# A change to a kernel

A Trainium2 kernel in Tile. Each change is traced through the code before it is run; then its result is given, and at the end why.

## The kernel

This version passes the check below.

~~~python
from contextlib import ExitStack
import concourse.bass as bass
import concourse.tile as tile
from concourse import mybir
from concourse._compat import with_exitstack
from concourse.masks import make_identity
F32 = mybir.dt.float32
BF16 = mybir.dt.bfloat16
F16 = mybir.dt.float16
I32 = mybir.dt.int32
AF = mybir.ActivationFunctionType
OP = mybir.AluOpType
AX = mybir.AxisListType
P = 128
ALPHA = 0.2
EPS = 1e-5
TILES = 35
GT = 5
PITCH = 36
CHUNK = 12
RUN = 64
KC = 4
def bcast(ap, parts=P):
    return bass.AP(tensor=ap.tensor, offset=ap.offset, ap=[[0, parts], *[list(x) for x in ap.ap]])
@with_exitstack
def kernel_body(ctx: ExitStack, tc: tile.TileContext, x, src, dst, w_heads, b_heads, a_heads,
                        g_heads, beta_heads, w_out, b_out, a_out, g_out, beta_out, router, w1, b1, w2, b2,
                        out):
    nc = tc.nc
    N, F = x.shape
    E = src.shape[0]
    H, D = b_heads.shape
    HD = H * D
    R1 = HD + H
    R2 = F + 1
    NE = w1.shape[0]
    KF = F // P
    KH = HD // P
    NB = -(-N // P)
    LAST = N - (NB - 1) * P
    EP = P - 1
    W = CHUNK * KC
    SEGS = -(-E // (EP * W))
    EC = SEGS * W
    REST = E - (EP - 1) * EC
    assert 3 * W <= REST <= EC
    CAP = TILES * P
    PIT = PITCH * P
    SLOTS = NB * PIT + E + RUN
    assert 2 * NB <= P and RUN <= (PITCH - TILES) * P
    CB = 7
    assert NB % CB == 0
    tiles = [TILES] * NB
    mean_tiles = (E - N) * LAST // N + LAST
    tiles[NB - 1] = min(TILES, -(-(mean_tiles + 256) // (P * GT)) * GT)
    RBL = 3
    NCH = -(-NB // RBL)
    ZROW = NB * P
    dram = ctx.enter_context(tc.tile_pool(name="dram", bufs=1, space=bass.MemoryType.DRAM))
    srt = dram.tile([2 * SLOTS, 1], F16, name="srt")
    srow = dram.tile([NB * PIT], BF16, name="srow")
    tab1 = dram.tile([NB * P + 1, R1], F32, name="tab1")
    ssrc1 = dram.tile([NB * P, H], F32, name="ssrc1")
    tab2 = dram.tile([NB * P + 1, R2], F32, name="tab2")
    const = ctx.enter_context(tc.tile_pool(name="const", bufs=1))
    banks = {}
    def psum_of(stage, es, **bufs):
        assert sum(bufs.values()) <= 8
        banks["pool"] = es.enter_context(tc.tile_pool(name=f"psum_{stage}", bufs=1, space=bass.MemoryType.PSUM))
        banks["bufs"] = bufs
    def bank(tag, name):
        return banks["pool"].tile([P, 512], F32, tag=tag, name=name, bufs=banks["bufs"][tag])
    ident = const.tile([P, P], F32, name="ident")
    make_identity(nc, ident)
    iota_n = const.tile([P, P], F32, name="iota_n")
    nc.gpsimd.iota(iota_n, pattern=[[1, P]], base=0, channel_multiplier=0, allow_small_or_imprecise_dtypes=True)
    iota_p = const.tile([P, 1], F32, name="iota_p")
    nc.gpsimd.iota(iota_p, pattern=[[0, 1]], base=0, channel_multiplier=1, allow_small_or_imprecise_dtypes=True)
    iota_e = const.tile([P, NE], F32, name="iota_e")
    nc.gpsimd.iota(iota_e, pattern=[[1, NE]], base=0, channel_multiplier=0, allow_small_or_imprecise_dtypes=True)
    zero = const.tile([1, R1], F32, name="zero")
    nc.vector.memset(zero, 0.0)
    nc.sync.dma_start(tab1[ZROW:, :], zero)
    nc.sync.dma_start(tab2[ZROW:, :], zero[:, :R2])
    dst_idx = [const.tile([P, RBL * PITCH], I32, name=f"dst_idx{c}") for c in range(NCH)]
    sloc = [const.tile([P, RBL * PITCH], F32, name=f"sloc{c}") for c in range(NCH)]
    over_i = const.tile([1, 1], I32, name="over_i")
    good = const.tile([P, 1], F32, name="good")
    s1 = const.tile([P, NB, H], F32, name="s1")
    s2 = const.tile([P, NB, 1], F32, name="s2")
    sel1 = const.tile([P, NB, 3, H], BF16, name="sel1")
    sel2 = const.tile([P, NB, 3, 1], BF16, name="sel2")
    def pieces(pool, to, of, k):
        left = pool.tile([P, NB, k], F32, name=f"left{k}")
        nc.vector.tensor_copy(to[:, :, 0, :], of)
        nc.vector.tensor_sub(left, of, to[:, :, 0, :])
        nc.vector.tensor_copy(to[:, :, 1, :], left)
        nc.vector.tensor_sub(left, left, to[:, :, 1, :])
        nc.vector.tensor_copy(to[:, :, 2, :], left)
    mid = ctx.enter_context(tc.tile_pool(name="mid_c", bufs=1))
    C2 = F + 2
    sort = ExitStack()
    psum_of("sort", sort, up=1, pos=1, run=1, pt=1, ph=2, pk=2)
    sp = sort.enter_context(tc.tile_pool(name="sort", bufs=1))
    sw = sort.enter_context(tc.tile_pool(name="sort_w", bufs=2))
    src_i = sp.tile([EP, EC], I32, name="src_i")
    dst_i = sp.tile([EP, EC], I32, name="dst_i")
    dig = sp.tile([EP, EC], F16, name="dig")
    kept = sp.tile([EP, 2, EC], F16, name="kept")
    tmp = sp.tile([EP, EC], I32, name="tmp")
    tmp2 = sp.tile([EP, EC], I32, name="tmp2")
    def load_edges(engine, to, of, lo, hi):
        rows = of[:(EP - 1) * EC].rearrange("(p c) -> p c", c=EC)
        for r0, r1 in ((0, P - 16), (P - 16, EP - 1)):
            engine.dma_start(to[r0:r1, lo:hi], rows[r0:r1, lo:hi])
        hi = min(hi, REST)
        engine.dma_start(to[EP - 1:, lo:hi], of[(EP - 1) * EC + lo:(EP - 1) * EC + hi].rearrange("(p c) -> p c", p=1))
    def blocks_of(lo, hi):
        nc.vector.tensor_single_scalar(tmp[:, lo:hi], src_i[:, lo:hi], 7, op=OP.logical_shift_right)
        nc.scalar.copy(dig[:, lo:hi], tmp[:, lo:hi])
    def numbers_kept():
        nc.vector.tensor_scalar(tmp, src_i, P - 1, 3, op0=OP.bitwise_and, op1=OP.logical_shift_left)
        nc.vector.tensor_single_scalar(tmp2, dst_i, 10, op=OP.logical_shift_right)
        nc.vector.scalar_tensor_tensor(kept[:, 0, :], tmp, 8.0, tmp2, op0=OP.add, op1=OP.add)
        nc.vector.tensor_single_scalar(tmp, dst_i, 1023, op=OP.bitwise_and)
        nc.scalar.copy(kept[:, 1, :], tmp)
    block_no = sp.tile([EP, NB, KC], F16, name="block_no")
    place_no = sp.tile([EP, RUN, KC], F16, name="place_no")
    before = sp.tile([P, P], F16, name="before")
    eye = sp.tile([P, P], F16, name="eye")
    ones = sp.tile([P, P], F32, name="ones")
    none = sp.tile([P, NB * PITCH], F16, name="none")
    whats = [sp.tile([EP, CHUNK, P, KC], F16, name=f"what{i}") for i in range(2)]
    B2 = 2 * NB
    start = sp.tile([P, 1], F32, name="start")
    count = sp.tile([P, SEGS * KC], F16, name="count")
    end = sp.tile([P, 1 + SEGS * KC], F32, name="end")
    left = sp.tile([EP, EC], F16, name="left")
    seg = [{} for _ in range(SEGS)]
    def by_column(of, g):
        return of[:, g * W:(g + 1) * W].rearrange("p (j k) -> p j k", k=KC)
    def over(of, n):
        return of[:, :, None, :].to_broadcast([EP, CHUNK, n, KC])
    def each(of, n):
        return of[:, None, :, :].to_broadcast([EP, CHUNK, n, KC])
    def lefts(g0, g1):
        cols = slice(g0 * W, g1 * W)
        digs = dig[:, cols].rearrange("p (s j k) -> p s j k", j=CHUNK, k=KC)
        to = left[:, cols].rearrange("p (s j k) -> p s j k", j=CHUNK, k=KC)
        nc.vector.memset(left[:, cols], 0.0)
        for d in range(1, CHUNK):
            same = sw.tile([EP, 10, CHUNK - 1, KC], F16, name="same")[:, :g1 - g0, d - 1:, :]
            nc.vector.tensor_tensor(same, digs[:, :, d:, :], digs[:, :, :CHUNK - d, :], op=OP.is_equal)
            nc.vector.tensor_add(to[:, :, d:, :], to[:, :, d:, :], same)
    def rows_of_blocks(g):
        here = seg[g]["here"] = sw.tile([EP, CHUNK, NB, KC], F16, name="here", bufs=5)
        nc.vector.tensor_tensor(here, over(by_column(dig, g), NB), each(block_no, NB), op=OP.is_equal)
    def counts_before(g):
        here = seg[g]["here"]
        up_ps = bank("up", "up_ps")
        for j in range(CHUNK):
            nc.tensor.matmul(up_ps[:, :NB * KC], before[:EP, :], here[:, j].rearrange("p b k -> p (b k)"),
                             start=(j == 0), stop=(j == CHUNK - 1))
        up = seg[g]["up"] = sw.tile([P, NB, KC], F16, name="up", bufs=3)
        nc.scalar.copy(up.rearrange("p b k -> p (b k)"), up_ps[:, :NB * KC])
        for i in range(2):
            nc.sync.dma_start(count[i * NB:(i + 1) * NB, g * KC:(g + 1) * KC], up[EP:, :, :])
    def places_before(g):
        mine = seg[g]["mine"] = sw.tile([EP, CHUNK, NB, KC], F16, name="mine", bufs=3)
        nc.vector.tensor_mul(mine, seg[g]["here"], each(seg[g]["up"][:EP], NB))
    def places(g):
        mine = seg[g]["mine"]
        pos = seg[g]["pos"] = bank("pos", "pos")
        for b in range(NB):
            nc.tensor.matmul(pos[:, :W], eye[:EP, :], mine[:, :, b, :], start=(b == 0), stop=(b == NB - 1))
    def both_sides(g):
        place = sw.tile([EP, W], F16, name="place")
        nc.vector.tensor_add(place, seg[g]["pos"][:EP, :W], left[:, g * W:(g + 1) * W])
        slot = seg[g]["slot"] = sw.tile([EP, CHUNK, RUN, KC], F16, name="slot")
        nc.vector.tensor_tensor(slot, over(place.rearrange("p (j k) -> p j k", k=KC), RUN), each(place_no, RUN),
                                op=OP.is_equal)
        for i in range(2):
            nc.vector.tensor_mul(whats[g % 2][:, :, i * NB:(i + 1) * NB, :], seg[g]["here"],
                                 over(by_column(kept[:, i], g), NB))
        c0 = g * KC
        nc.vector.tensor_tensor_scan(end[:B2, 1 + c0:1 + c0 + KC], count[:B2, c0:c0 + KC], count[:B2, c0:c0 + KC],
                                     initial=end[:B2, c0:c0 + 1], op0=OP.add, op1=OP.max)
        to = seg[g]["to"] = sw.tile([P, KC], I32, name="to")
        nc.vector.tensor_copy(to[:B2], end[:B2, c0:c0 + KC])
    def append(g):
        run_ps = bank("run", "run_ps")
        for k in range(KC):
            for j in range(CHUNK):
                nc.tensor.matmul(run_ps[:, k * RUN:(k + 1) * RUN], whats[g % 2][:, j, :, k], seg[g]["slot"][:, j, :, k],
                                 start=(j == 0), stop=(j == CHUNK - 1))
        run = sw.tile([P, KC, RUN], F16, name="run", bufs=3)
        nc.scalar.copy(run[:B2].rearrange("p k r -> p (k r)"), run_ps[:B2, :KC * RUN])
        for k in range(KC):
            nc.gpsimd.indirect_dma_start(
                out=srt, out_offset=bass.IndirectOffsetOnAxis(ap=seg[g]["to"][:B2, k:k + 1], axis=0),
                in_=run[:B2, k, :], in_offset=None)
        seg[g] = None
    C1 = HD + 2 * H
    wt = sp.tile([P, KF, C1], F32, name="wt")
    bias = sp.tile([P, C1], F32, name="bias")
    a_s = [sp.tile([P, H, D], F32, name=f"a_{i}") for i in range(2)]
    chunks = {}
    blocks = {}
    def feature_weights():
        pr = sp.tile([P, H, D], F32, name="pr")
        for i in range(2):
            to = slice(HD + i * H, HD + (i + 1) * H)
            for of in [wt[:, k, :] for k in range(KF)] + [bias]:
                nc.vector.tensor_mul(pr, of[:, :HD].rearrange("p (h d) -> p h d", h=H), a_s[i])
                nc.vector.tensor_reduce(of[:, to], pr, axis=AX.X, op=OP.add)
    def load_x(c):
        xc = sw.tile([P, CB, F], F32, name="xc", bufs=3)
        c0 = c * CB
        full = min(CB, N // P - c0)
        if full < CB:
            nc.vector.memset(xc[:, full, :], 0.0)
            nc.sync.dma_start(xc[:LAST, full, :], x[(NB - 1) * P:, :])
        nc.sync.dma_start(xc[:, :full, :], x[c0 * P:(c0 + full) * P, :].rearrange("(b p) f -> p b f", p=P))
        chunks[c] = {"x": xc}
    def spread(c):
        st = sw.tile([P, CB, nc.vector.BN_STATS_DIM], F32, name="st")
        mv = chunks[c]["mv"] = sw.tile([P, CB, 2], F32, name="mv")
        for i in range(CB):
            nc.vector.bn_stats(st[:, i, :], chunks[c]["x"][:, i, :])
            nc.vector.bn_aggr(mv[:, i, :], st[:, i, :])
        rstd = chunks[c]["rstd"] = sw.tile([P, CB], F32, name="rstd")
        nc.vector.tensor_scalar_add(rstd, mv[:, :, 1], EPS)
        nc.scalar.activation(rstd, rstd, AF.Sqrt)
    def scales(c):
        rstd = chunks[c]["rstd"]
        nc.vector.reciprocal(rstd, rstd)
        shift = chunks[c]["shift"] = sw.tile([P, CB], F32, name="shift")
        nc.vector.scalar_tensor_tensor(shift, chunks[c]["mv"][:, :, 0], -1.0, rstd, op0=OP.mult, op1=OP.mult)
    def normed_x(b):
        c, i = chunks[b // CB], b % CB
        xn = blocks[b] = sw.tile([P, F], F32, name="xn", bufs=3)
        nc.scalar.activation(xn, c["x"][:, i, :], AF.Identity, scale=c["rstd"][:, i:i + 1], bias=c["shift"][:, i:i + 1])
    def turned_x(b):
        pt = bank("pt", "pt")
        for k in range(KF):
            nc.tensor.transpose(pt[:, k * P:(k + 1) * P], blocks[b][:, k * P:(k + 1) * P], ident)
        blocks[b] = pt
    def turned_copy(b):
        xt = sw.tile([P, KF, P], F32, name="xt", bufs=3)
        nc.scalar.copy(xt.rearrange("p k n -> p (k n)"), blocks[b][:, :F])
        blocks[b] = xt
    def products(b):
        ph = bank("ph", "ph")
        pk = bank("pk", "pk")
        for to, cols in ((ph, slice(0, HD)), (pk[:, :2 * H], slice(HD, C1))):
            for k in range(KF):
                nc.tensor.matmul(to, blocks[b][:, k, :], wt[:, k, cols], start=(k == 0), stop=(k == KF - 1))
        blocks[b] = ph, pk
    def table_rows(b):
        ph, pk = blocks.pop(b)
        row = sw.tile([P, C1], F32, name="row", bufs=3)
        nc.vector.tensor_add(row[:, HD:], pk[:, :2 * H], bias[:, HD:])
        nc.vector.tensor_add(row[:, :HD], ph, bias[:, :HD])
        nc.scalar.copy(s1[:, b, :], row[:, R1:])
        nc.sync.dma_start(tab1[b * P:(b + 1) * P, :], row[:, :R1])
    def tick(n):
        for stage, behind in ((table_rows, 4), (products, 3), (turned_copy, 2), (turned_x, 1), (normed_x, 0)):
            if 0 <= n - behind < NB:
                stage(n - behind)
        if (n + 3) % CB == 0 and n + 3 < NB:
            spread((n + 3) // CB)
        if (n + 1) % CB == 0 and n + 1 < NB:
            scales((n + 1) // CB)
            if (n + 1) // CB + 2 < NB // CB:
                load_x((n + 1) // CB + 2)
    gam = mid.tile([P, KH], F32, name="gam")
    bet = mid.tile([P, KH], F32, name="bet")
    wo = mid.tile([P, KH, C2], F32, name="wo")
    bo = mid.tile([P, C2], F32, name="bo")
    ao = sp.tile([P, 2, F], F32, name="ao")
    ones_m = sp.tile([P, P], F32, name="ones_m")
    def load_middle():
        with nc.allow_non_contiguous_dma(reason="a column of 128 features"):
            nc.sync.dma_start(gam, g_heads.rearrange("h d -> (h d)").rearrange("(k p) -> p k", p=P))
            nc.sync.dma_start(bet, beta_heads.rearrange("h d -> (h d)").rearrange("(k p) -> p k", p=P))
        nc.sync.dma_start(wo[:, :, :F], w_out.rearrange("(k p) n -> p k n", p=P))
        nc.sync.dma_start(bo[:, :F], bcast(b_out))
        nc.sync.dma_start(ao, bcast(a_out.rearrange("(s f) -> s f", s=2)))
    def middle_weights():
        pr = sp.tile([P, F], F32, name="pr_m")
        for i in range(2):
            for of in [wo[:, k, :] for k in range(KH)] + [bo]:
                nc.vector.scalar_tensor_tensor(pr, of[:, :F], 1.0, ao[:, 1 - i, :], op0=OP.mult, op1=OP.mult,
                                               accum_out=of[:, F + i:F + i + 1])
        pw = bank("ph", "pw")
        for k in range(KH):
            nc.tensor.matmul(pw[:, :C2], ones_m, wo[:, k, :], start=(k == 0), stop=(k == KH - 1))
        nc.vector.tensor_sub(bo, bo, pw[:, :C2])
    with tc.manual_schedule():
        load_edges(nc.sync, src_i, src, 0, 3 * W)
        nc.vector.memset(src_i[:, REST:], NB * P)
        nc.vector.memset(dst_i[:, REST:], 0)
        load_edges(nc.sync, src_i, src, 3 * W, EC)
        load_edges(nc.scalar, dst_i, dst, 0, EC)
        nc.scalar.dma_start(wt[:, :, :HD], w_heads.rearrange("(k p) n -> p k n", p=P))
        nc.scalar.dma_start(bias[:, :HD], bcast(b_heads.rearrange("h d -> (h d)")))
        for i, part in enumerate((a_heads[:, D:], a_heads[:, :D])):
            nc.scalar.dma_start(a_s[i], bcast(part))
        for c in range(2):
            load_x(c)
        nc.gpsimd.iota(block_no, pattern=[[1, NB], [0, KC]], base=0, channel_multiplier=0,
                       allow_small_or_imprecise_dtypes=True)
        nc.gpsimd.iota(place_no, pattern=[[1, RUN], [0, KC]], base=0, channel_multiplier=0,
                       allow_small_or_imprecise_dtypes=True)
        nc.gpsimd.memset(none, 0.0)
        for what in whats:
            nc.gpsimd.memset(what[:, :, 2 * NB:, :], 0.0)
        for i in range(2):
            nc.sync.dma_start(srt[i * SLOTS:i * SLOTS + NB * PIT, :].rearrange("(p c) k -> p (c k)", p=P), none)
        nc.vector.tensor_scalar(before, iota_n, iota_p, None, op0=OP.is_gt)
        nc.vector.tensor_copy(eye, ident)
        nc.vector.memset(ones, 1.0)
        nc.vector.memset(ones_m, 1.0)
        nc.vector.tensor_single_scalar(start, iota_p, float(NB), op=OP.is_ge)
        nc.vector.tensor_scalar_mul(start, start, float(SLOTS - NB * PIT))
        nc.vector.scalar_tensor_tensor(start, iota_p, float(PIT), start, op0=OP.mult, op1=OP.add)
        nc.vector.tensor_copy(end[:, :1], start)
        blocks_of(0, 3 * W)
        stages = [(both_sides, 1), (append, 0), (places_before, 3), (places, 2), (rows_of_blocks, 5), (counts_before, 4)]
        FIRST = -5
        ticks = list(range(-3, NB + 4))
        todo = {FIRST + 1: [lambda: blocks_of(3 * W, EC), numbers_kept, lambda: lefts(0, 4)], FIRST + 2: [feature_weights],
                1: [lambda: lefts(4, 14)], 4: [load_middle], 7: [lambda: lefts(14, 24)], 15: [lambda: lefts(24, SEGS)],
                20: [middle_weights]}
        spent = 0
        for t in range(FIRST, SEGS):
            for n, (stage, ahead) in enumerate(stages):
                if 0 <= t + ahead < SEGS:
                    stage(t + ahead)
                if n in (1, 5):
                    due = len(ticks) * (2 * (t + 1) + (n + 3) // 4) // (2 * SEGS)
                    if spent < min(due, len(ticks)):
                        tick(ticks[spent])
                        spent += 1
            for of in todo.pop(t, []):
                of()
        assert spent == len(ticks) and not todo
        most = sp.tile([P, 2], F32, name="most")
        nc.vector.tensor_reduce(most[:NB, :1], count[:NB], axis=AX.X, op=OP.max)
        nc.vector.tensor_single_scalar(most[:NB, :1], most[:NB, :1], float(RUN), op=OP.is_gt)
        nc.vector.tensor_sub(most[:NB, 1:], end[:NB, SEGS * KC:], start[:NB])
        room = sp.tile([P, 1], F32, name="room")
        nc.vector.tensor_single_scalar(room, iota_p, float(NB - 1), op=OP.is_ge)
        nc.vector.tensor_scalar(room, room, float((tiles[NB - 1] - TILES) * P), float(CAP), op0=OP.mult, op1=OP.add)
        nc.vector.tensor_tensor(most[:NB, 1:], most[:NB, 1:], room[:NB], op=OP.is_gt)
        over_ps = bank("pos", "over_ps")
        nc.tensor.matmul(over_ps[:, :2], ones[:NB, :], most[:NB, :], start=True, stop=True)
        nc.vector.tensor_reduce(good, over_ps[:, :2], axis=AX.X, op=OP.max)
        nc.vector.tensor_scalar_min(good, good, 1.0)
        nc.vector.tensor_copy(over_i, good[:1, :])
        nc.vector.tensor_scalar(good, good, -1.0, 1.0, op0=OP.mult, op1=OP.add)
        pieces(sp, sel1, s1, H)
        nc.sync.dma_start(ssrc1.rearrange("(b p) h -> p b h", p=P), s1)
    sort.close()
    def read_back(pool, c):
        n = min(RBL, NB - c * RBL) * PITCH
        t0 = c * RBL * PIT
        got = pool.tile([P, 2, P], F16, name="got", bufs=2)
        for i in range(2):
            nc.sync.dma_start(got[:n, i, :], srt[i * SLOTS + t0:i * SLOTS + t0 + n * P, :].rearrange(
                "(t p) k -> t (p k)", p=P))
        yield
        num = pool.tile([P, P], I32, name="num")
        nc.vector.tensor_scalar_mul(num[:n], got[:n, 0, :], good[:n])
        own = pool.tile([P, P], I32, name="own")
        nc.vector.tensor_single_scalar(own[:n], num[:n], 3, op=OP.logical_shift_right)
        lf = pool.tile([P, P], F32, name="lf")
        nc.vector.tensor_scalar_add(lf[:n], own[:n], -1.0)
        nc.vector.tensor_single_scalar(num[:n], num[:n], 7, op=OP.bitwise_and)
        df = pool.tile([P, P], F32, name="df")
        nc.vector.scalar_tensor_tensor(df[:n], num[:n], 1024.0, got[:n, 1, :], op0=OP.mult, op1=OP.add)
        void = pool.tile([P, P], F32, name="void")
        nc.vector.tensor_single_scalar(void[:n], lf[:n], 0.0, op=OP.is_lt)
        nc.vector.scalar_tensor_tensor(df[:n], void[:n], float(2 * ZROW), df[:n], op0=OP.mult, op1=OP.add)
        nc.vector.tensor_scalar_min(df[:n], df[:n], float(ZROW))
        lb = pool.tile([P, P], BF16, name="lb", bufs=2)
        nc.vector.tensor_copy(lb[:n], lf[:n])
        pe = bank("mid", "pe")
        nc.tensor.transpose(pe[:, :n], df[:n, :], ident[:n, :n])
        nc.tensor.transpose(pe[:, P:P + n], lf[:n, :], ident[:n, :n])
        yield
        nc.sync.dma_start(srow[t0:t0 + n * P].rearrange("(t p) -> t p", p=P), lb[:n])
        nc.vector.tensor_copy(dst_idx[c][:, :n], pe[:, :n])
        nc.vector.tensor_copy(sloc[c][:, :n], pe[:, P:P + n])
    def edge_weights(pool, ee, sc):
        lr = pool.tile(list(sc.shape), F32, name="lr", bufs=2)
        nc.vector.scalar_tensor_tensor(lr, sc, ALPHA, sc, op0=OP.mult, op1=OP.max)
        nc.scalar.activation(ee, lr, AF.Exp, scale=-1.0)
    def edges(es, layer, table, sel, k, width, block_done, more=None):
        row = width + k
        GB = 6 if k > 1 else 8
        RB = 6
        eb = es.enter_context(tc.tile_pool(name=f"edge_b{layer}", bufs=1))
        if k > 1:
            iota_ps = bank("iota", "iota_ps")
            nc.vector.tensor_copy(iota_ps[:, :P], iota_n)
        groups = [(b, g) for b in range(NB) for g in range(tiles[b] // GT)]
        now = [{} for _ in groups]
        accs = {}
        def tile_of(n, name, shape, bufs, dtype=F32):
            now[n][name] = eb.tile(shape, dtype, name=name, bufs=bufs)
            return now[n][name]
        def where(n):
            b, g = groups[n]
            return b, b // RBL, (b % RBL) * PITCH + g * GT
        def sources(n):
            b, g = groups[n]
            r0 = b * PIT + g * GT * P
            nc.sync.dma_start(tile_of(n, "rb", [P, GT * P], RB, BF16), bcast(srow[r0:r0 + GT * P]))
        def gather(n):
            b, c, t0 = where(n)
            gt = tile_of(n, "gt", [P, GT, row], GB)
            for j in range(GT):
                nc.gpsimd.indirect_dma_start(
                    out=gt[:, j, :], out_offset=None, in_=table,
                    in_offset=bass.IndirectOffsetOnAxis(ap=dst_idx[c][:, t0 + j:t0 + j + 1], axis=0))
        def one_hot(n):
            nc.vector.tensor_scalar(tile_of(n, "ot", [P, GT * P], 3, BF16), now[n]["rb"], iota_p, None, op0=OP.is_equal)
        def source_sums(n):
            ot = now[n]["ot"]
            ps = now[n]["ps"] = bank("ps", "ps")
            for j in range(GT):
                nc.tensor.matmul(ps[:, j * 3 * k:(j + 1) * 3 * k], ot[:, j * P:(j + 1) * P],
                                 sel[:, groups[n][0]].rearrange("p t k -> p (t k)"), start=True, stop=True)
        def weigh(n):
            ssum = eb.tile([P, GT, k], F32, name="ssum", bufs=2)
            nc.vector.tensor_reduce(ssum, now[n]["ps"][:, :GT * 3 * k].rearrange("p (j t k) -> p j k t", j=GT, t=3),
                                    axis=AX.X, op=OP.add)
            nc.vector.tensor_add(ssum, ssum, now[n]["gt"][:, :, width:])
            if k > 1:
                ee = now[n]["ee"] = bank("ee", "ee")[:, :GT * k].rearrange("p (j k) -> p j k", j=GT)
            else:
                ee = tile_of(n, "ee", [P, GT, k], 3)
            edge_weights(eb, ee, ssum)
        def messages(n):
            b, c, t0 = where(n)
            gt, ee = now[n]["gt"], now[n]["ee"]
            hot = tile_of(n, "hot", [P, GT, P], 3)
            sl = sloc[c][:, t0:t0 + GT]
            if k > 1:
                nc.vector.tensor_tensor(hot, iota_ps[:, None, :P].to_broadcast([P, GT, P]),
                                        sl[:, :, None].to_broadcast([P, GT, P]), op=OP.is_equal)
                msg = tile_of(n, "msg", [P, GT, width], 3)
                nc.vector.tensor_mul(msg.rearrange("p j (h d) -> p j h d", h=k),
                                     gt[:, :, :width].rearrange("p j (h d) -> p j h d", h=k),
                                     ee[:, :, :, None].to_broadcast([P, GT, k, width // k]))
            else:
                now[n]["msg"] = gt
                for j in range(GT):
                    nc.vector.tensor_scalar(hot[:, j, :], iota_n, sl[:, j:j + 1], ee[:, j, :],
                                            op0=OP.is_equal, op1=OP.mult)
        def add(n):
            b, g = groups[n]
            last = tiles[b] // GT - 1
            if g == 0:
                accs[b] = bank("acc", "acc")
            for j in range(GT):
                nc.tensor.matmul(accs[b][:, :width], now[n]["hot"][:, j, :], now[n]["msg"][:, j, :width],
                                 start=(g == 0 and j == 0), stop=(g == last and j == GT - 1))
            now[n] = None
            return b if g == last else None
        stages = [(weigh, 2), (messages, 1), (source_sums, 4), (add, 0), (one_hot, 5), (sources, 5 + RB), (gather, GB)]
        running = []
        t = -5 - RB
        with tc.manual_schedule():
            if layer == 1:
                for _ in read_back(eb, 0):
                    pass
                running.append((t, read_back(eb, 1)))
            while t < len(groups) or running or (more and more(len(groups))):
                if layer == 1 and 0 <= t < len(groups) and t % (RBL * TILES // GT) == 0:
                    c = groups[t][0] // RBL + 2
                    if c < NCH:
                        running.append((t, read_back(eb, c)))
                for stage, ahead in stages:
                    if 0 <= t + ahead < len(groups):
                        b = stage(t + ahead)
                        if b is not None:
                            running.append((t + 2, block_done(b, accs.pop(b)[:, :width])))
                for of in list(running):
                    if of[0] <= t and next(of[1], True):
                        running.remove(of)
                if more and t < len(groups):
                    more()
                t += 1
    def every_edge(es, layer, table, ssrc, k, width):
        row = width + k
        rows = NB * P
        EP = 125
        EC = E // EP
        assert EP * EC == E
        gd = es.enter_context(tc.tile_pool(name=f"any_d{layer}", bufs=1, space=bass.MemoryType.DRAM))
        gc = es.enter_context(tc.tile_pool(name=f"any_c{layer}", bufs=1))
        gw = es.enter_context(tc.tile_pool(name=f"any_w{layer}", bufs=1))
        sums = gd.tile([rows + P, width], F32, name=f"sums{layer}")
        zeros = gc.tile([P, width], F32, name="zeros")
        nc.vector.memset(zeros, 0.0)
        for b in range(NB + 1):
            nc.sync.dma_start(sums[b * P:(b + 1) * P, :], zeros)
        lower = gc.tile([P, P], F32, name="lower")
        nc.vector.tensor_scalar(lower, iota_n, iota_p, None, op0=OP.is_lt)
        with tc.For_i(0, EC, 1) as i:
            si = gw.tile([EP, 1], I32, name="si")
            nc.sync.dma_start(si, src.rearrange("(p c) -> p c", p=EP)[:, bass.ds(i, 1)])
            di = gw.tile([EP, 1], I32, name="di")
            nc.sync.dma_start(di, dst.rearrange("(p c) -> p c", p=EP)[:, bass.ds(i, 1)])
            gt = gw.tile([EP, row], F32, name="gt_any")
            nc.gpsimd.indirect_dma_start(out=gt, out_offset=None, in_=table,
                                         in_offset=bass.IndirectOffsetOnAxis(ap=di, axis=0))
            sg = gw.tile([EP, k], F32, name="sg")
            nc.gpsimd.indirect_dma_start(out=sg, out_offset=None, in_=ssrc,
                                         in_offset=bass.IndirectOffsetOnAxis(ap=si, axis=0))
            nc.vector.tensor_add(sg, sg, gt[:, width:])
            ee = gw.tile([EP, k], F32, name="ee_any")
            edge_weights(gw, ee, sg)
            hv = gt[:, :width].rearrange("p (h d) -> p h d", h=k)
            nc.vector.tensor_mul(hv, hv, ee[:, :, None].to_broadcast([EP, k, width // k]))
            sf = gw.tile([EP, 1], F32, name="sf")
            nc.vector.tensor_copy(sf, si)
            wide = gw.tile([EP, P], F32, name="wide")
            nc.vector.tensor_copy(wide, sf.to_broadcast([EP, P]))
            pt = bank("pt", "pt_any")
            nc.tensor.transpose(pt[:, :EP], wide, ident[:EP, :EP])
            same = gw.tile([EP, EP], F32, name="same")
            nc.vector.tensor_scalar(same, pt[:EP, :EP], sf, None, op0=OP.is_equal)
            prev = gw.tile([EP, EP], F32, name="prev")
            nc.vector.tensor_mul(prev, same, lower[:EP, :EP])
            many = gw.tile([EP, 1], F32, name="many")
            nc.vector.tensor_reduce(many, prev, axis=AX.X, op=OP.max)
            to = gw.tile([EP, 1], F32, name="to")
            nc.vector.tensor_scalar(to, iota_p[:EP], float(rows), sf, op0=OP.add, op1=OP.subtract)
            nc.vector.scalar_tensor_tensor(to, to, many, sf, op0=OP.mult, op1=OP.add)
            ti = gw.tile([EP, 1], I32, name="ti")
            nc.vector.tensor_copy(ti, to)
            acc = bank("acc", "acc_any")
            nc.tensor.matmul(acc[:EP, :width], same, gt[:, :width], start=True, stop=True)
            old = gw.tile([EP, width], F32, name="old")
            nc.gpsimd.indirect_dma_start(out=old, out_offset=None, in_=sums,
                                         in_offset=bass.IndirectOffsetOnAxis(ap=ti, axis=0))
            nc.vector.tensor_add(old, old, acc[:EP, :width])
            nc.gpsimd.indirect_dma_start(out=sums, out_offset=bass.IndirectOffsetOnAxis(ap=ti, axis=0),
                                         in_=old, in_offset=None)
        return sums
    def middle(ms):
        mw = ms.enter_context(tc.tile_pool(name="mid_w", bufs=2))
        def block_done(b, acc):
            av = acc.rearrange("p (h d) -> p h d", h=H)
            mean = mw.tile([P, H], F32, name="mean")
            nc.vector.tensor_reduce(mean, av, axis=AX.X, op=OP.add)
            nc.vector.tensor_scalar_mul(mean, mean, 1.0 / D)
            hc = mw.tile([P, H, D], F32, name="hc")
            nc.vector.tensor_sub(hc, av, mean[:, :, None].to_broadcast([P, H, D]))
            sq = mw.tile([P, H, D], F32, name="sq")
            nc.scalar.activation(sq, hc, AF.Square)
            yield
            rs = mw.tile([P, H], F32, name="rs")
            nc.vector.tensor_reduce(rs, sq, axis=AX.X, op=OP.add)
            nc.vector.tensor_scalar(rs, rs, 1.0 / D, EPS, op0=OP.mult, op1=OP.add)
            nc.scalar.activation(rs, rs, AF.Sqrt)
            yield
            nc.vector.reciprocal(rs, rs)
            nc.vector.tensor_mul(hc, hc, rs[:, :, None].to_broadcast([P, H, D]))
            hf = hc.rearrange("p h d -> p (h d)")
            pt = bank("mid", "pt2")
            for k in range(KH):
                nc.tensor.transpose(pt[:, k * P:(k + 1) * P], hf[:, k * P:(k + 1) * P], ident)
            yield
            yield
            ht = mw.tile([P, KH, P], F32, name="ht")
            ex = mw.tile([P, KH, P], F32, name="ex")
            for k in range(KH):
                nc.scalar.activation(ht[:, k, :], pt[:, k * P:(k + 1) * P], AF.Relu, scale=gam[:, k:k + 1],
                                     bias=bet[:, k:k + 1])
                nc.scalar.activation(ex[:, k, :], pt[:, k * P:(k + 1) * P], AF.Exp, scale=gam[:, k:k + 1],
                                     bias=bet[:, k:k + 1])
            yield
            nc.vector.scalar_tensor_tensor(ht, ex, 1.0, ht, op0=OP.min, op1=OP.add)
            ph = bank("mid", "ph2")
            for k in range(KH):
                nc.tensor.matmul(ph[:, :C2], ht[:, k, :], wo[:, k, :], start=(k == 0), stop=(k == KH - 1))
            yield
            yield
            row = mw.tile([P, C2], F32, name="row2")
            nc.vector.tensor_add(row, ph[:, :C2], bo)
            nc.sync.dma_start(tab2[b * P:(b + 1) * P, :], row[:, :R2])
            nc.vector.tensor_copy(s2[:, b, :], row[:, R2:])
        return block_done
    def tail(ts):
        BB = 4
        tp = ts.enter_context(tc.tile_pool(name="tok_c", bufs=1))
        tw = ts.enter_context(tc.tile_pool(name="tok_w", bufs=2))
        gam2 = tp.tile([P, F], F32, name="gam2")
        nc.scalar.dma_start(gam2, bcast(g_out))
        bet2 = tp.tile([P, F], F32, name="bet2")
        nc.scalar.dma_start(bet2, bcast(beta_out))
        rws = tp.tile([P, KF, NE], F32, name="rws")
        nc.scalar.dma_start(rws, router.rearrange("(k p) e -> p k e", p=P))
        w1s = tp.tile([P, NE, KF, F], F32, name="w1s")
        nc.scalar.dma_start(w1s, w1.rearrange("e (k p) n -> p e k n", p=P))
        b1s = tp.tile([P, NE, KF], F32, name="b1s")
        nc.scalar.dma_start(b1s, b1)
        b2s = tp.tile([NE, F], F32, name="b2s")
        nc.scalar.dma_start(b2s, b2)
        w2s = tp.tile([P, NE, KF, F], F32, name="w2s")
        for e in range(NE):
            nc.scalar.dma_start(w2s[:, e], w2[e].rearrange("(k p) n -> p k n", p=P))
        def load_x(c0):
            xq = tw.tile([P, BB, F], F32, name="xq", bufs=4)
            nb = min(BB, NB - c0)
            full = min(nb, N // P - c0)
            if full < nb:
                nc.vector.memset(xq[:, full, :], 0.0)
                nc.sync.dma_start(xq[:LAST, full, :], x[(NB - 1) * P:, :])
            if full:
                nc.sync.dma_start(xq[:, :full, :], x[c0 * P:(c0 + full) * P, :].rearrange("(b p) f -> p b f", p=P))
            return xq
        def scale_of(of):
            s6 = tw.tile([P, nc.vector.BN_STATS_DIM], F32, name="s6")
            m2 = tw.tile([P, 2], F32, name="m2")
            nc.vector.bn_stats(s6, of)
            nc.vector.bn_aggr(m2, s6)
            r = tw.tile([P, 1], F32, name="r")
            nc.vector.tensor_scalar_add(r, m2[:, 1:], EPS)
            nc.scalar.activation(r, r, AF.Sqrt)
            return m2, r
        def normed(to, of, m2, r):
            nc.vector.reciprocal(r, r)
            nc.vector.tensor_scalar(to, of, m2[:, 0:1], r, op0=OP.subtract, op1=OP.mult)
        state = {"next": load_x(0), "credit": 0.0}
        todo = []
        def block_done(b, acc):
            i = b % BB
            c0 = b - i
            nb = min(BB, NB - c0)
            if i == 0:
                while len(todo) > 1:
                    more(1)
                state["x"] = state["next"]
                if c0 + BB < NB:
                    state["next"] = load_x(c0 + BB)
                state["tokt"] = tw.tile([P, KF, BB * P], F32, name="tokt", bufs=3)
                state["logits"] = tw.tile([P, BB, NE], F32, name="logits", bufs=3)
            xq, tokt, logits = state["x"], state["tokt"], state["logits"]
            xc = xq[:, i, :]
            m2, r = scale_of(acc)
            yield
            hb = tw.tile([P, F], F32, name="hb")
            normed(hb, acc, m2, r)
            nc.vector.tensor_mul(hb, hb, gam2)
            nc.vector.tensor_add(hb, hb, bet2)
            ex = tw.tile([P, F], F32, name="ex2")
            nc.scalar.activation(ex, hb, AF.Exp)
            yield
            nc.vector.tensor_scalar(ex, ex, 1.0, -1.0, op0=OP.min, op1=OP.add)
            nc.vector.scalar_tensor_tensor(ex, hb, 0.0, ex, op0=OP.max, op1=OP.add)
            nc.vector.tensor_add(xc, xc, ex)
            m2, r = scale_of(xc)
            yield
            tok = tw.tile([P, F], F32, name="tok")
            normed(tok, xc, m2, r)
            nc.vector.tensor_add(xc, xc, tok)
            pt = bank("pt", "pt3")
            for k in range(KF):
                nc.tensor.transpose(pt[:, k * P:(k + 1) * P], tok[:, k * P:(k + 1) * P], ident)
            yield
            yield
            nc.scalar.copy(tokt[:, :, i * P:(i + 1) * P], pt[:, :F].rearrange("p (k n) -> p k n", k=KF))
            yield
            pl = bank("pt", "pl")
            for k in range(KF):
                nc.tensor.matmul(pl[:, :NE], tokt[:, k, i * P:(i + 1) * P], rws[:, k, :],
                                 start=(k == 0), stop=(k == KF - 1))
            yield
            yield
            nc.vector.tensor_copy(logits[:, i, :], pl[:, :NE])
            if i == nb - 1:
                comb = tw.tile([P, BB, NE], F32, name="comb", bufs=3)
                yield from routes(logits[:, :nb, :], nb, comb[:, :nb])
                todo.append(experts(c0, nb, xq, tokt, comb))
        def routes(logits, nb, comb):
            def over_experts(v):
                return v[:, :, None].to_broadcast([P, nb, NE])
            def scratch(name, *dims):
                return tw.tile([P, BB, *dims], F32, name=name)[:, :nb]
            iota_b = iota_e[:, None, :].to_broadcast([P, nb, NE])
            red = scratch("red")
            nc.vector.tensor_reduce(red, logits, axis=AX.X, op=OP.max)
            nc.vector.tensor_sub(logits, logits, over_experts(red))
            prob = scratch("prob", NE)
            nc.scalar.activation(prob, logits, AF.Exp)
            yield
            nc.vector.tensor_reduce(red, prob, axis=AX.X, op=OP.add)
            nc.vector.reciprocal(red, red)
            nc.vector.tensor_mul(prob, prob, over_experts(red))
            tops = []
            for i in range(2):
                top = scratch(f"top{i}")
                nc.vector.tensor_reduce(top, prob, axis=AX.X, op=OP.max)
                eq = scratch(f"eq{i}", NE)
                nc.vector.tensor_tensor(eq, prob, over_experts(top), op=OP.is_equal)
                nc.vector.scalar_tensor_tensor(eq, eq, -float(NE), iota_b, op0=OP.mult, op1=OP.add)
                lowest = scratch(f"lowest{i}")
                nc.vector.tensor_reduce(lowest, eq, axis=AX.X, op=OP.min)
                nc.vector.tensor_scalar_add(lowest, lowest, float(NE))
                one = scratch(f"one{i}", NE)
                nc.vector.tensor_tensor(one, iota_b, over_experts(lowest), op=OP.is_equal)
                if i == 0:
                    nc.vector.scalar_tensor_tensor(prob, one, -2.0, prob, op0=OP.mult, op1=OP.add)
                tops.append((top, one))
                yield
            (t0, o0), (t1, o1) = tops
            nc.vector.tensor_add(red, t0, t1)
            nc.vector.tensor_scalar_max(red, red, 1e-12)
            nc.vector.reciprocal(red, red)
            for t, o in tops:
                nc.vector.tensor_mul(t, t, red)
                nc.vector.tensor_mul(o, o, over_experts(t))
            nc.vector.tensor_add(comb, o0, o1)
        def experts(c0, nb, xq, tokt, comb):
            W = nb * P
            pairs = [(i, min(i + 2, nb)) for i in range(0, nb, 2)]
            ct = tw.tile([NE, BB * P], F32, name="ct")
            def combine():
                pc = bank("ffn", "pc")
                for i in range(nb):
                    nc.tensor.transpose(pc[:NE, i * P:(i + 1) * P], comb[:, i, :], ident)
                return lambda: nc.vector.tensor_copy(ct[:, :W], pc[:NE, :W])
            def biases(lo, hi):
                pb2 = bank("ffn", "pb2")
                for i in range(lo, hi):
                    nc.tensor.matmul(pb2[:, (i - lo) * F:(i - lo + 1) * F], ct[:, i * P:(i + 1) * P], b2s,
                                     start=True, stop=True)
                return lambda: nc.vector.tensor_add(
                    xq[:, lo:hi, :], xq[:, lo:hi, :], pb2[:, :(hi - lo) * F].rearrange("p (i f) -> p i f", f=F))
            def inner(e, f, h1):
                ph = bank("ffn", "ph3")
                for k in range(KF):
                    nc.tensor.matmul(ph[:, :W], w1s[:, e, k, f * P:(f + 1) * P], tokt[:, k, :W],
                                     start=(k == 0), stop=(k == KF - 1))
                return lambda: nc.scalar.activation(h1[:, f, :W], ph[:, :W], AF.Gelu, bias=b1s[:, e, f:f + 1])
            def outer(e, lo, hi, h1):
                py = bank("ffn", "py")
                for i in range(lo, hi):
                    for k in range(KF):
                        nc.tensor.matmul(py[:, (i - lo) * F:(i - lo + 1) * F], h1[:, k, i * P:(i + 1) * P],
                                         w2s[:, e, k, :], start=(k == 0), stop=(k == KF - 1))
                def take():
                    for i in range(lo, hi):
                        nc.vector.scalar_tensor_tensor(xq[:, i, :], py[:, (i - lo) * F:(i - lo + 1) * F],
                                                       comb[:, i, e:e + 1], xq[:, i, :], op0=OP.mult, op1=OP.add)
                return take
            def all_steps():
                yield combine()
                h1s = {}
                for e in range(NE + 1):
                    if e < NE:
                        h1s[e] = tw.tile([P, KF, BB * P], F32, name="h1")
                        for f in range(KF):
                            yield inner(e, f, h1s[e])
                    for lo, hi in pairs:
                        if e == 0:
                            yield biases(lo, hi)
                        else:
                            yield outer(e - 1, lo, hi, h1s[e - 1])
            behind = []
            todo_steps = all_steps()
            while True:
                if len(behind) > 1:
                    behind.pop(0)()
                take = next(todo_steps, None)
                if take is None:
                    break
                behind.append(take)
                yield True
            for take in behind:
                take()
                yield True
            if c0 + nb == NB:
                nc.sync.dma_start(out[(NB - 1) * P:, :], xq[:LAST, nb - 1, :])
                nb -= 1
            if nb:
                nc.sync.dma_start(out[c0 * P:(c0 + nb) * P, :].rearrange("(b p) f -> p b f", p=P), xq[:, :nb, :])
        def more(steps=None):
            if steps is None:
                state["credit"] = min(state["credit"] + 1.5, 2.0)
                steps = int(state["credit"])
                state["credit"] -= steps
            some = bool(todo)
            while todo and steps:
                if next(todo[0], None):
                    steps -= 1
                else:
                    todo.pop(0)
            return some
        return block_done, more
    with ExitStack() as es:
        psum_of("first", es, acc=2, ps=2, ee=2, mid=1, iota=1)
        edges(es, 1, tab1, sel1, H, HD, middle(es))
        pieces(es.enter_context(tc.tile_pool(name="sel2", bufs=1)), sel2, s2, 1)
    with ExitStack() as es:
        psum_of("second", es, acc=2, ps=2, ffn=3, pt=1)
        done, more = tail(es)
        edges(es, 2, tab2, sel2, 1, F, done, more)
    with tc.If(nc.values_load(over_i[:1, :1], min_val=0, max_val=1) > 0):
        with ExitStack() as es:
            psum_of("first_any", es, acc=2, pt=2, mid=1)
            sums = every_edge(es, 1, tab1, ssrc1, H, HD)
            done = middle(es)
            bw = es.enter_context(tc.tile_pool(name="back", bufs=2))
            for b in range(NB):
                got = bw.tile([P, HD], F32, name="got")
                nc.sync.dma_start(got, sums[b * P:(b + 1) * P, :])
                for _ in done(b, got):
                    pass
        with ExitStack() as es:
            psum_of("second_any", es, acc=1, pt=2, ffn=3)
            gd = es.enter_context(tc.tile_pool(name="any_s", bufs=1, space=bass.MemoryType.DRAM))
            ssrc2 = gd.tile([NB * P, 1], F32, name="ssrc2")
            with nc.allow_non_contiguous_dma(reason="one element of a node"):
                nc.sync.dma_start(ssrc2.rearrange("(b p) h -> p b h", p=P), s2)
            sums = every_edge(es, 2, tab2, ssrc2, 1, F)
            done, more = tail(es)
            bw = es.enter_context(tc.tile_pool(name="back2", bufs=2))
            for b in range(NB):
                got = bw.tile([P, F], F32, name="got2")
                nc.sync.dma_start(got, sums[b * P:(b + 1) * P, :])
                for _ in done(b, got):
                    pass
                more(NE * 64)
def kernel(**inputs):
    import numpy as np
    import concourse.bacc as bacc
    from concourse.bass_utils import run_bass_kernel_spmd
    a = {k: np.asarray(v) for k, v in inputs.items()}
    H, D, F = a["L0_gnn_W_heads"].shape
    NE = a["L0_ffn_b1"].shape[0]
    laid = {
        "x": a["x"],
        "src": a["src"],
        "dst": a["dst"],
        "w_heads": a["L0_gnn_W_heads"].transpose(2, 0, 1).reshape(F, H * D),
        "b_heads": a["L0_gnn_b_heads"],
        "a_heads": a["L0_gnn_a_heads"],
        "g_heads": a["L0_gnn_g_heads"],
        "beta_heads": a["L0_gnn_beta_heads"],
        "w_out": a["L0_gnn_W_out"].T,
        "b_out": a["L0_gnn_b_out"],
        "a_out": a["L0_gnn_a_out"],
        "g_out": a["L0_gnn_g_out"],
        "beta_out": a["L0_gnn_beta_out"],
        "router": a["L0_ffn_router_w"].T,
        "w1": a["L0_ffn_w1"],
        "b1": a["L0_ffn_b1"].reshape(NE, F // P, P).transpose(2, 0, 1),
        "w2": a["L0_ffn_w2"],
        "b2": a["L0_ffn_b2"],
    }
    nc = bacc.Bacc("TRN2", target_bir_lowering=False, num_devices=1)
    arrays, args = {}, []
    for name, v in laid.items():
        v = np.ascontiguousarray(v)
        arrays[f"in_{name}_dram"] = v
        args.append(nc.dram_tensor(f"in_{name}_dram", v.shape, mybir.dt.from_np(v.dtype), kind="ExternalInput").ap())
    args.append(nc.dram_tensor("out_dram", a["x"].shape, F32, kind="ExternalOutput").ap())
    with tile.TileContext(nc) as tc:
        kernel_body(tc, *args)
    r = run_bass_kernel_spmd(nc, [arrays], core_ids=[0])
    return r.results[0]["out_dram"]
~~~

## The check

Each version is built for the chip and then run in the instruction-level simulator with its race detector on. The run must end, and the outputs must be finite and agree with the reference within bounds. A version can fail by a data race, a semaphore race, a deadlock, NaN or inf, wrong values, a read of memory that it has not written, or a refusal by the build. The simulator fills memory that was never written with NaN and refuses most reads of bytes that still belong to an earlier tile. Tile gives a tile its slot at its first write; tiles of one tag take their slots in the order in which the code first writes them, while other ready work may be reordered; a deadlock over slots is found when the kernel is built.

## Change 1, to the kernel above

~~~diff
--- before.py
+++ after.py
@@ -445,12 +445,12 @@
         def messages(n):
             b, c, t0 = where(n)
             gt, ee = now[n]["gt"], now[n]["ee"]
-            hot = tile_of(n, "hot", [P, GT, P], 3)
+            hot = tile_of(n, "hot", [P, GT, P], 4 if k > 1 else 5)
             sl = sloc[c][:, t0:t0 + GT]
             if k > 1:
                 nc.vector.tensor_tensor(hot, iota_ps[:, None, :P].to_broadcast([P, GT, P]),
                                         sl[:, :, None].to_broadcast([P, GT, P]), op=OP.is_equal)
-                msg = tile_of(n, "msg", [P, GT, width], 3)
+                msg = tile_of(n, "msg", [P, GT, width], 4)
                 nc.vector.tensor_mul(msg.rearrange("p j (h d) -> p j h d", h=k),
                                      gt[:, :, :width].rearrange("p j (h d) -> p j h d", h=k),
                                      ee[:, :, :, None].to_broadcast([P, GT, k, width // k]))
@@ -570,6 +570,7 @@
             yield
             nc.vector.reciprocal(rs, rs)
             nc.vector.tensor_mul(hc, hc, rs[:, :, None].to_broadcast([P, H, D]))
+            yield
             hf = hc.rearrange("p h d -> p (h d)")
             pt = bank("mid", "pt2")
             for k in range(KH):
@@ -585,6 +586,7 @@
                                      bias=bet[:, k:k + 1])
             yield
             nc.vector.scalar_tensor_tensor(ht, ex, 1.0, ht, op0=OP.min, op1=OP.add)
+            yield
             ph = bank("mid", "ph2")
             for k in range(KH):
                 nc.tensor.matmul(ph[:, :C2], ht[:, k, :], wo[:, k, :], start=(k == 0), stop=(k == KH - 1))
@@ -669,6 +671,7 @@
             tok = tw.tile([P, F], F32, name="tok")
             normed(tok, xc, m2, r)
             nc.vector.tensor_add(xc, xc, tok)
+            yield
             pt = bank("pt", "pt3")
             for k in range(KF):
                 nc.tensor.transpose(pt[:, k * P:(k + 1) * P], tok[:, k * P:(k + 1) * P], ident)
@@ -804,7 +807,7 @@
             return some
         return block_done, more
     with ExitStack() as es:
-        psum_of("first", es, acc=2, ps=2, ee=2, mid=1, iota=1)
+        psum_of("first", es, acc=2, ps=3, ee=1, mid=1, iota=1)
         edges(es, 1, tab1, sel1, H, HD, middle(es))
         pieces(es.enter_context(tc.tile_pool(name="sel2", bufs=1)), sel2, s2, 1)
     with ExitStack() as es:
~~~

### Trace

1. The hunks.
 - `messages`: tag `hot` goes from 3 buffers to 4 (layer 1) or 5 (layer 2), and `msg` from 3 to 4.
 - `middle.block_done`: a `yield` between the `hc` multiply and the `pt2` transposes (tag `mid`).
 - Same generator: a `yield` between the `ht` add and the `ph2` matmuls (tag `mid`).
 - `tail.block_done`: a `yield` before `pt3` (tag `pt`, one bank).
 - `psum_of("first", ...)`: `ps` 2 to 3, `ee` 2 to 1.

2. `hot` and `msg`. `ph` fills [P, 512] from `slice(0, HD)`, so HD = 512. One `hot` is 5·128·4 = 2560 B per partition and one `msg` is 10240 B. Layer 1 grows by 12800 B, layer 2 by 5120 B. In layer 1 the large tags are `gt` 6·5·(512+H)·4, about 62 KB, `msg` 40960, `hot` 10240, `rb` 7680 and `ot` 3840. That is near 125 KB before the smaller pools, against about 208 KiB usable by the Trainium skill's SBUF page. For layer 2, NE is not printed, so its total cannot be formed. More buffers only loosen reuse.

3. Banks: 2+3+1+1+1 = 8, so `assert sum(bufs.values()) <= 8` holds. Does one `ee` bank close a cycle? At tick t, `weigh(t+2)` precedes `messages(t+1)`. The Exp of group t+2 (ACT) therefore needs the bank that the DVE `tensor_mul` of group t+1 reads later in the code. The DVE work of `weigh(t+2)` does not need that Exp, so DVE reaches the multiply and frees the bank. By engine queues there is no cycle here. Whether the builder's slot search also tolerates it is not printed, so this stays a possible fault.

4. `mid` has one bank and three users: `pe`, `pt2`, `ph2`. With 35/5 = 7 groups per block, the last `add` of block b is at tick 7b+6, and `block_done` starts at 7b+8; call that u0.
 - Before: `pt2` written u2, read u4; `ph2` written u5, read u7.
 - After: u2 multiply, `pt2` written u3, read u5; u6 `ht`, `ph2` written u7, read u9.
 The next block starts at u7 and writes its `pt2` at u10, after u9. Blocks of full length do not overlap each other.

5. Does `read_back` fit between them? It is appended when `t % (RBL * TILES // GT) == 0`, every 21 ticks. It loads `got` at 21m, writes `pe` at 21m+1 and reads it at 21m+2. Take m = 1: `got` at 21, `pe` written at 22, read at 23. Block 1 ends at t = 13, so u0 = 15. Its new `ph2` write is u7 = 22 and its read u9 = 24. Before the change the `ph2` read was at 22, and block 1, appended to `running` at 13, precedes the `read_back` appended at 21. The read thus came ahead of the `pe` write, an exact fit.

6. Follow tick 22 after the change. Block 1 runs first: PE issues `nc.tensor.matmul(ph[:, :C2], ...)` into the `mid` bank. Then `read_back` issues `nc.tensor.transpose(pe[:, :n], ...)`, which needs that one bank. It is freed only after `nc.vector.tensor_add(row, ph[:, :C2], bo)` at tick 24. At tick 23 DVE has `nc.vector.tensor_copy(dst_idx[c][:, :n], pe[:, :n])`, which waits for the `pe` transposes. So the transposes wait for the `row` add, which stands behind the `dst_idx` copy on DVE, which waits for the transposes. The Trainium skill's PSUM page gives the VectorE queue as strict FIFO, so the add cannot overtake.

7. Could a reordering at build escape? The loop is under `with tc.manual_schedule():`, whose name and hand-staggered ticks keep the written order. The first-write order of the tag (`ph2`, then `pe`) is fixed as well.

8. Does m = 1 happen? It needs c = 3 < NCH, so NB > 9. `lefts(24, SEGS)` with SEGS of at least 25 gives EC of at least 1200 and E above 151000. At `CAP` = 4480 edges a block, NB must be at least 34 for the regular path to hold them. `NB % CB == 0` then makes it 35 or more. The collision recurs at ticks 43, 64 and on.

9. `pt` in layer 2: `pt3` now written u4, read u6; `pl` written u7, read u9; the next block's `pt3` comes at u11. No overlap. `tok` (2 buffers) is written at u3, read at u4 and rewritten at u10. This closes.

10. Ranking: the `mid` cycle at ticks 22 to 24 follows from the printed order on PE and DVE, and is met in layer 1 whatever the data. The `ee` order is a lesser suspicion pointing to the same class. Slot cycles are found when the kernel is built, so the forecast is a deadlock there, with `pe` waiting for the bank of `ph2`.

Verdict before the run: it deadlocks (chance of passing: 4 in 100).

### Result

The version deadlocked.

~~~text
DeadlockException: Deadlock detected!
Tile pe_7633 (needed by I-7634, InstMatmult from kernel.py::389) is waiting for a slot of tag 'mid' of pool 'psum_first' (bufs=1); all of that tag's slots are held by ph2_7606.
Tile rb_7709 (needed by I-7710, InstDMACopy from kernel.py::419) is waiting for a slot of tag 'rb' (without tag= or offset=, a tile's tag is its name) of pool 'edge_b1' (bufs=6); all of that tag's slots are held by rb_7400, rb_7447, rb_7489, rb_7542, rb_7588, rb_7660.
Tile gt_7759 (needed by I-7762, InstDMACopy from kernel.py::424) is waiting for a slot of tag 'gt' (without tag= or offset=, a tile's tag is its name) of pool 'edge_b1' (bufs=6); all of that tag's slots are held by gt_7449, gt_7491, gt_7544, gt_7590, gt_7662, gt_7711.
If the tiles on a line above must be live at the same time, raise bufs= for their tag or give some of them another tag.
  line 877, in kernel: with tile.TileContext(nc) as tc:
~~~

## Trying a fix

Steps 5 and 6 found it: pe_7633 from line 389 waits for the one `mid` bank held by ph2_7606. The `rb` and `gt` lines follow from that stall. Starting `read_back` five ticks later keeps both new yields and the bank split.

~~~diff
--- before.py
+++ after.py
@@ -479,5 +479,5 @@
                 running.append((t, read_back(eb, 1)))
             while t < len(groups) or running or (more and more(len(groups))):
-                if layer == 1 and 0 <= t < len(groups) and t % (RBL * TILES // GT) == 0:
+                if layer == 1 and 0 <= t < len(groups) and t % (RBL * TILES // GT) == 5:
                     c = groups[t][0] // RBL + 2
                     if c < NCH:
~~~

Modulo 7, `pt2` holds the bank from tick 4 to 6 and `ph2` from 1 to 3. Now `pe` is written at 6, after the older generator's `pt2` read, and read at 0. Chunk m+2 is ready by 21m+7, before `sources` needs it at 21m+31. The short last block may overlap its predecessor, but reads keep write order. Layer 2's unprinted space total is the main remaining risk. Chance of passing: 88 in 100.

The patched version passed the check.

The run confirms that moving `read_back` by five ticks cures the cycle with both `mid` yields and `ee=1` kept; the patched version was not run on a chip. No hunk of the change is given up. Chunk m+2 is ready 24 ticks before `sources` wants it, not 29. The literal 5 suits 7 groups a block. `ps=3` passed only together with the larger `hot` and `msg`, so it is not proven alone.

## Why change 1 failed

The rule comes from the code and the written order that `tc.manual_schedule()` keeps on each engine: with one buffer for a tag, no tile may be first written between another tile's write and its last read if that tile's reader stands, on one engine held to that order, behind a reader that needs the new tile.

Before the change the `row` add of block 1 came at tick 22, ahead of the `pe` write in `running`, so the bank was free when `read_back` asked for it.

On a chip. The build stops while the instructions are being ordered, so no program exists and nothing reaches a chip.

The trace in hindsight. Steps 5 and 6 decided it and hold: u7 = 22 and u9 = 24 straddle the `pe` write and its copy. Recounted, the later collisions of step 8 at ticks 43 and 64 (blocks 4 and 7) also hold.

Step 7 read the kept order from the name `manual_schedule`; the result fits it. Step 8 inferred SEGS, E and NB from `lefts(24, SEGS)`, as the shapes are not printed. Step 9 closes for blocks of 7 groups; a shorter last block was not counted there, and the patched version passed with the last block that these inputs give, whose length is not printed.

The lesser suspicion of steps 3 and 10, one `ee` bank, is cleared: the patched version keeps `ee=1` and passes. Step 2 left layer 2's space open; the passing build shows that it fits.

To carry over. When yields are added to a generator whose tiles share a one-buffer tag with another generator, lay every write and last read of that tag on one tick line, including the generator that runs only every 21 ticks, and, where a write falls between another tile's write and its last read, check that this last read does not stand, on one in-order engine, behind a read of the new tile.
